# A change to a kernel

A Trainium2 kernel in Tile for eight cores. Each change is traced through the code before it is run; then its result is given, and at the end why.

## The inputs

From the reference program:

~~~python
kernel_name = 'mk_adaln_d1_jaxref_r8_c24b73'
~~~

The reference program's inputs, by name, type and shape, before any split over the cores:

~~~text
L0_attn_x: bfloat16 [4, 512, 256]
L0_attn_wq: bfloat16 [256, 256]
L0_attn_wk: bfloat16 [256, 256]
L0_attn_wv: bfloat16 [256, 256]
L0_attn_wo: bfloat16 [256, 256]
L0_ffn_gate_w: bfloat16 [32, 256]
L0_ffn_gate_up_proj: bfloat16 [32, 192, 256]
L0_ffn_down_proj: bfloat16 [32, 256, 96]
L0_ffn_shared_gate_w: bfloat16 [512, 256]
L0_ffn_shared_up_w: bfloat16 [512, 256]
L0_ffn_shared_down_w: bfloat16 [256, 512]
L0_ffn_shared_expert_gate_w: bfloat16 [1, 256]
L0_c: bfloat16 [4, 256]
L0_wmod: bfloat16 [256, 1536]
~~~

## The kernel

This version passes the check below.

~~~python
import concourse.bass as bass
import concourse.tile as tile
from concourse import mybir
from concourse.masks import make_identity
AF = mybir.ActivationFunctionType
ALU = mybir.AluOpType
AX = mybir.AxisListType
ET = mybir.EngineType
BF = mybir.dt.bfloat16
F32 = mybir.dt.float32
I32 = mybir.dt.int32
HEADROOM = 80.0
MAX_SPREAD = 148.0
FLAG_AT = 0.99
GROUPS = [list(range(8))]
def input_shard_spec():
    allc = ("core_a", "core_b", "hbm")
    return {
        "L0_attn_x": (("core_a", "core_b"), None, None),
        "L0_c": (("core_a", "core_b"), None),
        "L0_ffn_gate_up_proj": (allc, None, None),
        "L0_ffn_down_proj": (allc, None, None),
        "L0_ffn_shared_gate_w": (allc, None),
        "L0_ffn_shared_up_w": (allc, None),
        "L0_ffn_shared_down_w": (None, allc),
    }
def kernel(tc, ins, outs):
    nc = tc.nc
    x = ins["L0_attn_x"]
    wq, wk, wv, wo = (ins["L0_attn_w" + s] for s in "qkvo")
    gw = ins["L0_ffn_gate_w"]
    gu = ins["L0_ffn_gate_up_proj"]
    dn = ins["L0_ffn_down_proj"]
    sgw, suw, sdw = ins["L0_ffn_shared_gate_w"], ins["L0_ffn_shared_up_w"], ins["L0_ffn_shared_down_w"]
    segw = ins["L0_ffn_shared_expert_gate_w"]
    cin, wmod = ins["L0_c"], ins["L0_wmod"]
    out = outs[0]
    import contextlib
    with contextlib.ExitStack() as st:
        man = contextlib.ExitStack()
        man.enter_context(tc.manual_schedule(engines={ET.PE, ET.Activation, ET.DVE, ET.Pool}))
        cp = st.enter_context(tc.tile_pool(name="const", bufs=1))
        wp = st.enter_context(tc.tile_pool(name="work", bufs=2))
        pa = st.enter_context(tc.tile_pool(name="pacc", bufs=2, space=bass.MemoryType.PSUM))
        pt = st.enter_context(tc.tile_pool(name="ptp", bufs=2, space=bass.MemoryType.PSUM))
        pbig = contextlib.ExitStack()
        pb = pbig.enter_context(tc.tile_pool(name="pbig", bufs=2, space=bass.MemoryType.PSUM))
        def big(dt=F32):
            return pb.tile([128, 1024], dt, name="big", tag="big")
        def acc():
            return pa.tile([128, 512], F32, name="acc", tag="acc")
        def tp(shape, dt):
            return pt.tile(shape, dt, name="tp", tag="tp")
        x_sb = cp.tile([128, 4, 256], BF, name="x_sb")
        xv = x[0].rearrange("(t p) d -> p t d", p=128)
        nc.sync.dma_start(out=x_sb[:, 0:2], in_=xv[:, 0:2])
        nc.scalar.dma_start(out=x_sb[:, 2:4], in_=xv[:, 2:4])
        w_sb = {nm: cp.tile([128, 2, 256], BF, name="w_sb_" + nm) for nm in "kqvo"}
        def wload(eng, nm, w):
            eng.dma_start(out=w_sb[nm][:], in_=w.rearrange("(b p) i -> p b i", p=128))
        cT = cp.tile([128, 2], BF, name="cT")
        nc.scalar.dma_start(out=cT[:], in_=cin[0].rearrange("(k p) -> p k", p=128))
        wload(nc.sync, "k", wk)
        wload(nc.scalar, "q", wq)
        wm = cp.tile([128, 2, 1536], BF, name="wm")
        wmv = wmod.rearrange("(k p) j -> p k j", p=128)
        gu_sb = cp.tile([128, 6, 256], BF, name="gu_sb")
        nc.sync.dma_start(out=gu_sb[:], in_=gu.rearrange("e n d -> (e n) d").rearrange("(j p) d -> p j d", p=128))
        nc.sync.dma_start(out=wm[:, :, 0:512], in_=wmv[:, :, 0:512])
        nc.scalar.dma_start(out=wm[:, :, 512:1536], in_=wmv[:, :, 512:1536])
        wload(nc.sync, "v", wv)
        dn_sb = cp.tile([128, 4, 2, 96], BF, name="dn_sb")
        nc.sync.dma_start(out=dn_sb[:].rearrange("p e b f -> p (e b) f"),
                          in_=dn.rearrange("e n d -> (e n) d").rearrange("(j p) d -> p j d", p=128))
        sh_sb = cp.tile([128, 256], BF, name="sh_sb")
        nc.sync.dma_start(out=sh_sb[0:64], in_=sgw[:, :])
        nc.sync.dma_start(out=sh_sb[64:128], in_=suw[:, :])
        sd_sb = cp.tile([128, 2, 64], BF, name="sd_sb")
        nc.sync.dma_start(out=sd_sb[:], in_=sdw.rearrange("(b p) f -> p b f", p=128))
        gw_sb = cp.tile([33, 256], BF, name="gw_sb")
        nc.sync.dma_start(out=gw_sb[0:32], in_=gw[:, :])
        nc.sync.dma_start(out=gw_sb[32:33], in_=segw[:, :])
        wload(nc.sync, "o", wo)
        pid_sp = nc.sync.partition_id()
        own_sp = pid_sp % 2
        x_own = cp.tile([128, 2, 256], BF, name="x_own")
        nc.sync.dma_start(out=x_own[:], in_=x[0, bass.ds(own_sp * 256, 256), :].rearrange("(t p) d -> p t d", p=128))
        own_pe = nc.tensor.partition_id() % 2
        own_off = own_pe * 256
        wz = cp.tile([128, 512], BF, name="wz")
        ws = cp.tile([128, 1], F32, name="ws")
        wqT = cp.tile([128, 2, 16, 32], BF, name="wqT")
        wkT = cp.tile([128, 2, 16, 32], BF, name="wkT")
        identf = cp.tile([128, 128], F32, name="identf")
        ident = cp.tile([128, 128], BF, name="ident")
        mhalf = cp.tile([128, 4], F32, name="mhalf")
        ones16 = cp.tile([128, 1], F32, name="ones16")
        head = cp.tile([128, 1], F32, name="head")
        hmask = cp.tile([128, 4, 32], BF, name="hmask")
        bones = cp.tile([128, 80], F32, name="bones")
        bo4 = cp.tile([128, 4], F32, name="bo4")
        vaug = cp.tile([128, 4, 16, 17], BF, name="vaug")
        sel = cp.tile([33, 9, 128], BF, name="sel")
        modB = cp.tile([128, 6], F32, name="modB")
        gb = cp.tile([128, 256], F32, name="gb")
        gbr = cp.tile([128, 256], F32, name="gbr")
        gbm = cp.tile([128, 256], F32, name="gbm")
        gbn = cp.tile([128, 256], F32, name="gbn")
        screp = cp.tile([128, 2, 128], BF, name="screp")
        woT = cp.tile([128, 2, 256], BF, name="woT")
        gwf = cp.tile([33, 256], F32, name="gwf")
        gwT = cp.tile([128, 2, 33], F32, name="gwT")
        gs_sb = cp.tile([128, 4, 4, 128], BF, name="gs_sb")
        ds_sb = cp.tile([128, 4, 256], BF, name="ds_sb")
        mv = cp.tile([128, 4, 2], F32, name="mv")
        h_tok = cp.tile([128, 4, 256], BF, name="h_tok")
        rstd = cp.tile([128, 4], F32, name="rstd")
        vcp, acp, gcp = nc.vector.tensor_copy, nc.scalar.copy, nc.gpsimd.tensor_copy
        def warm(n, cols=512):
            p = pt.tile([128, 512], F32, name="tp", tag="tp")
            for _ in range(n):
                nc.tensor.matmul(p[:, 0:cols], wz[:, 0:128], wz[:, 0:cols], start=True, stop=True)
        nc.vector.memset(wz[:], 0.0)
        nc.scalar.activation(ws[:], wz[:, 0:1], AF.Tanh)
        make_identity(nc, identf[:])
        nc.gpsimd.memset(mhalf[:], -0.5)
        nc.gpsimd.memset(bones[:], 0.0)
        nc.gpsimd.memset(hmask[:], 0.0)
        warm(6)
        nc.vector.memset(wkT[:], 0.0)
        nc.vector.memset(wqT[:], 0.0)
        nc.vector.memset(sel[:], 0.0)
        qM = cp.tile([128, 2, 4, 4, 128], BF, name="qM")
        nc.vector.memset(qM[:, 1], 0.0)
        nc.gpsimd.memset(qM[:, 0, 2:4], 0.0)
        bst = [cp.tile([128, 6], F32, name=f"bst{i}") for i in range(4)]
        def bn(i):
            nc.vector.bn_stats(bst[i][:], x_sb[:, i, :])
        def aggr(i):
            nc.vector.bn_aggr(mv[:, i, :], bst[i][:])
        def rs(i):
            nc.vector.tensor_scalar(rstd[:, i:i + 2], mv[:, i:i + 2, 1], 1e-5, None, op0=ALU.add)
            nc.gpsimd.tensor_tensor(rstd[:, i:i + 2], rstd[:, i:i + 2], mhalf[:, 0:2], op=ALU.pow)
        def norm(i):
            nc.vector.tensor_scalar(h_tok[:, i, :], x_sb[:, i, :], mv[:, i, 0:1], rstd[:, i:i + 1],
                                    op0=ALU.subtract, op1=ALU.mult)
        def wtr(nm):
            p = tp([128, 2, 256], BF)
            for k in range(2):
                for b in range(2):
                    nc.tensor.transpose(p[:, k, b * 128:(b + 1) * 128], w_sb[nm][:, b, k * 128:(k + 1) * 128], ident[:])
            return p
        def wev(p, dst, padded, engs):
            for k in range(2):
                if padded:
                    engs[k](dst[:, k, :, 0:16], p[:, k, :].rearrange("p (h d) -> p h d", d=16))
                else:
                    engs[k](dst[:, k, :], p[:, k, :])
        bn(0)
        bn(1)
        vcp(ident[:], identf[:])
        aggr(0)
        aggr(1)
        bn(2)
        rs(0)
        bn(3)
        aggr(2)
        hc = cp.tile([128, 2], F32, name="hc")
        nc.vector.tensor_scalar(hc[:], cT[:], 0.5, None, op0=ALU.mult)
        aggr(3)
        thc = cp.tile([128, 2], F32, name="thc")
        nc.scalar.activation(thc[:], cT[:], AF.Tanh, scale=0.5)
        sc = cp.tile([128, 2], BF, name="sc")
        nc.vector.scalar_tensor_tensor(sc[:], thc[:], 1.0, hc[:], op0=ALU.add, op1=ALU.mult)
        rs(2)
        wev(wtr("k"), wkT, True, (acp, acp))
        nc.vector.tensor_reduce(ones16[:], identf[:, 16:128:32], axis=AX.X, op=ALU.add)
        nc.vector.tensor_reduce(bo4[:], identf[:].rearrange("p (g r) -> p g r", g=4)[:, :, 0:16], axis=AX.X, op=ALU.add)
        wev(wtr("q"), wqT, True, (acp, acp))
        norm(0)
        norm(1)
        modA = cp.tile([128, 4], F32, name="modA")
        pmA = tp([128, 4], F32)
        for q in range(2):
            for b in range(2):
                for k in range(2):
                    nc.tensor.matmul(pmA[:, 2 * q + b:2 * q + b + 1], wm[:, k, q * 256 + b * 128:q * 256 + b * 128 + 128],
                                     sc[:, k:k + 1], start=k == 0, stop=k == 1)
        vcp(modA[:, 0:2], pmA[:, 0:2])
        nc.vector.tensor_scalar(modA[:, 2:4], pmA[:, 2:4], 1.0, None, op0=ALU.add)
        norm(2)
        norm(3)
        nc.vector.tensor_scalar(head[:], ones16[:], HEADROOM, None, op0=ALU.mult)
        vcp(hmask[:, :, 16], bo4[:])
        vcp(bones[:].rearrange("p (b r) -> p b r", r=20)[:, :, 0:4], bo4[:].unsqueeze(1).to_broadcast([128, 4, 4]))
        mine = cp.tile([128, 3, 2, 2, 128], BF, name="mine")
        mine_ds = cp.tile([128, 1280], BF, name="mine_ds")
        every = cp.tile([128, 8, 3 * 512], BF, name="every")
        every_ds = cp.tile([128, 8, 1280], BF, name="every_ds")
        every_d = every_ds[:, :, 0:768]
        every_s = every_ds[:, :, 768:1280]
        def gutr(k):
            p = pa.tile([128, 768], BF, name="acc", tag="acc")
            for j in range(6):
                nc.tensor.transpose(p[:, j * 128:(j + 1) * 128], gu_sb[:, j, k * 128:(k + 1) * 128], ident[:])
            return p[:].rearrange("p (e g f c) -> p g f e c", e=4, g=2, f=3)
        def guev(p, k, g, cpy):
            cpy(mine[:, :, g, k, :].rearrange("p f (e c) -> p f e c", e=4), p[:, g])
        def spread(f, dst, src):
            with tc.collective(replica_groups=GROUPS, shared_outs=[dst[:]], sems=1, stream="w%d" % f) as cc:
                (recv,) = cc.sems
                inc = cc.remote_dma_broadcast_einops(dst[:], src, remote_sem=recv, repeat="R p f -> S p R f")
                cc.wait_inc(recv, inc, acquire=[dst[:]])
        hT = cp.tile([128, 2, 512], BF, name="hT")
        hp = [pb.tile([128, 512], BF, name="big", tag="big") for _ in range(2)]
        def htr(i):
            for k in range(2):
                nc.tensor.transpose(hp[k][:, i * 128:(i + 1) * 128], h_tok[:, i, k * 128:(k + 1) * 128], ident[:])
        wvT = cp.tile([128, 2, 256], BF, name="wvT")
        dcp = cp.tile([128, 2, 3, 4, 32], BF, name="dcp")
        gp0 = gutr(0)
        htr(0)
        htr(1)
        guev(gp0, 0, 0, acp)
        guev(gp0, 0, 1, acp)
        htr(2)
        htr(3)
        nc.vector.tensor_scalar(hT[:, 0, :], hp[0][:], modA[:, 2:3], modA[:, 0:1], op0=ALU.mult, op1=ALU.add)
        nc.scalar.activation(hT[:, 1, :], hp[1][:], AF.Identity, scale=modA[:, 3:4], bias=modA[:, 1:2])
        hold = {}
        pmS = cp.tile([128, 6], F32, name="pmS")
        def mod_a(qi):
            misc, q = hold["misc"], (3, 4, 2)[qi]
            for b in range(2):
                for k in range(2):
                    nc.tensor.matmul(misc[:, 2 * qi + b:2 * qi + b + 1], wm[:, k, q * 256 + b * 128:q * 256 + b * 128 + 128],
                                     sc[:, k:k + 1], start=k == 0, stop=k == 1)
        def mod_ev():
            vcp(pmS[:], hold["misc"][:, 0:6])
        def gwt_pe():
            p = hold["gwt"] = tp([128, 2, 33], F32)
            for k in range(2):
                nc.tensor.transpose(p[:, k, :], gwf[:, k * 128:(k + 1) * 128], identf[0:33, 0:33])
        def gwt_dve():
            vcp(gwT[:], hold["gwt"][:])
        def gb_pe():
            p = hold["gb"] = tp([128, 256], F32)
            for k in range(2):
                nc.tensor.matmul(p[:], screp[:, k, :], wm[:, k, 1280:1536], start=k == 0, stop=k == 1)
        def gb_act():
            acp(gbr[:], hold["gb"][:])
        def mod_dve():
            sg = cp.tile([128, 2], F32, name="sga")
            mg = cp.tile([128, 2], F32, name="mga")
            src = pmS[:, 4:6]
            nc.vector.tensor_scalar(sg[:], src, 0.0, 2.0, op0=ALU.is_ge, op1=ALU.mult)
            nc.vector.tensor_scalar(mg[:], src, 0.25, None, op0=ALU.max)
            vcp(modB[:, 0:2], pmS[:, 0:2])
            nc.vector.scalar_tensor_tensor(mg[:], src, -1.0, mg[:], op0=ALU.mult, op1=ALU.max)
            nc.vector.tensor_scalar(modB[:, 2:4], pmS[:, 2:4], 1.0, None, op0=ALU.add)
            nc.vector.scalar_tensor_tensor(modB[:, 4:6], sg[:], -1.0, mg[:], op0=ALU.add, op1=ALU.mult)
            for b in range(2):
                nc.vector.tensor_scalar(w_sb["o"][:, b, :], w_sb["o"][:, b, :], modB[:, 4 + b:5 + b], None, op0=ALU.mult)
        gp1 = gutr(1)
        pwv = wtr("v")
        guev(gp1, 1, 0, vcp)
        guev(gp1, 1, 1, vcp)
        wev(pwv, wvT, False, (vcp, vcp))
        nc.gpsimd.memset(vaug[:, :, :, 16:17], 1.0)
        spread(0, every, mine[:].rearrange("p f g k c -> p (f g k c)"))
        kT = cp.tile([128, 4, 512], BF, name="kT")
        qT = cp.tile([128, 4, 256], BF, name="qT")
        kab = cp.tile([128, 4], F32, name="kab")
        ksum = cp.tile([128, 4], F32, name="ksum")
        qab = cp.tile([128, 4, 256], BF, name="qab")
        ubd = cp.tile([128, 4, 128], BF, name="ubd")
        def kproj(b, p):
            for k in range(2):
                nc.tensor.matmul(p, wkT[:, k, 4 * b:4 * b + 4, :].rearrange("p h d -> p (h d)"), hT[:, k, :], start=k == 0, stop=k == 1)
        def kevac(b, p, on_act):
            if on_act:
                nc.scalar.activation(kT[:, b, :], p, AF.Identity, bias=ones16[:], accum_out=ksum[:, b:b + 1])
            else:
                nc.vector.tensor_scalar(kT[:, b, :], p, ones16[:], 0.0, op0=ALU.add, op1=ALU.add, accum_out=ksum[:, b:b + 1])
        def kmax_r(b):
            nc.vector.tensor_reduce(kab[:, b:b + 1], kT[:, b, :], axis=AX.X, op=ALU.max, apply_absolute_value=True)
        def kmax_u(b):
            nc.vector.tensor_scalar(ubd[:, b, :], hmask[:].rearrange("p g r -> p (g r)"), kab[:, b:b + 1], -1.0, op0=ALU.mult, op1=ALU.mult)
        def kmax(b):
            kmax_r(b)
            kmax_u(b)
        pq = {}
        def qproj(b, slot):
            for k in range(2):
                nc.tensor.matmul(pq[b], wqT[:, k, 4 * b:4 * b + 4, :].rearrange("p h d -> p (h d)"),
                                 hT[:, k, bass.ds(own_off, 256)], start=slot == 0 and k == 0, stop=k == 1, skip_group_check=True)
        def qabs(b, src, n=1):
            nc.scalar.activation(qab[:, b:b + n, :].rearrange("p b q -> p (b q)"), src, AF.Abs)
        def bound(b):
            nc.tensor.matmul(pq[b], ubd[:, b, :], qab[:, b, :], start=False, stop=True, skip_group_check=True)
        def vproj(i2):
            p = tp([128, 2, 256], F32)
            for j in range(2):
                i = 2 * i2 + j
                for k in range(2):
                    nc.tensor.matmul(p[:, j, :], hT[:, k, i * 128:(i + 1) * 128], wvT[:, k, :], start=k == 0, stop=k == 1)
            return p
        def vevac(i2, p, cpy):
            cpy(vaug[:, 2 * i2:2 * i2 + 2, :, 0:16], p[:].rearrange("p t (h d) -> p t h d", d=16))
        units = [(t, b, gp) for t in range(2) for b in range(4) for gp in range(2)]
        sbuf = {}
        pv = {}
        def masked(u):
            return u >= 4
        def qmask(t, b, cpy=gcp, gs=range(4)):
            for g in gs:
                cpy(qM[32 * g:32 * g + 32, t, b, g, :], qT[32 * g:32 * g + 32, b, t * 128:(t + 1) * 128])
        def scores(u, s):
            t, b, gp = units[u]
            for kt in range(4):
                if masked(u):
                    nc.tensor.matmul(s[:, kt * 256:(kt + 1) * 256], kT[:, b, kt * 128:(kt + 1) * 128],
                                     qM[:, t, b, 2 * gp:2 * gp + 2, :].rearrange("p g q -> p (g q)"), start=True, stop=True)
                    continue
                for j in range(2):
                    g = 2 * gp + j
                    nc.tensor.matmul(s[:, j * 512 + kt * 128:j * 512 + (kt + 1) * 128],
                                     kT[32 * g:32 * g + 32, b, kt * 128:(kt + 1) * 128],
                                     qT[32 * g:32 * g + 32, b, t * 128:(t + 1) * 128], start=True, stop=True)
        def weigh(u, s, pr):
            nc.scalar.activation(pr[:], s[:], AF.Exp)
        def values(u, pr):
            t, b, gp = units[u]
            for j in range(2):
                h = 4 * b + 2 * gp + j
                for kt in range(4):
                    o = kt * 256 + j * 128 if masked(u) else j * 512 + kt * 128
                    nc.tensor.matmul(pv[t][:, h * 17:h * 17 + 17], pr[:, o:o + 128], vaug[:, kt, h, :], start=kt == 0, stop=kt == 3)
        prs = {}
        def expo(u):
            prs[u] = wp.tile([128, 1024], BF, name="pr", bufs=10)
            weigh(u, sbuf[u], prs[u])
        def snext(u, busy=0):
            sbuf[u] = big()
            if busy:
                nc.tensor.matmul(sbuf[u][:, 0:busy], wz[:, 0:128], wz[:, 0:busy], start=True, stop=True)
            scores(u, sbuf[u])
        def dum(t):
            if t not in pv:
                pv[t] = acc()
            for _ in range(2):
                nc.tensor.matmul(pv[t][:, 272:512], wz[:, 0:128], wz[:, 0:240], start=True, stop=True)
        def val(u):
            if units[u][0] not in pv:
                pv[units[u][0]] = acc()
            values(u, prs[u])
        def unit(u):
            expo(u)
            if u + 2 < len(units):
                snext(u + 2)
            val(u)
        def qevac(b, on_act=False):
            if on_act:
                nc.scalar.activation(qT[:, b, :], pq[b], AF.Identity, bias=head[:])
            else:
                nc.vector.tensor_scalar(qT[:, b, :], pq[b], head[:], None, op0=ALU.add)
        bonesv = bones[:, 0:64].rearrange("p (b h) -> p b h", h=16)
        kbd = cp.tile([128, 4, 16], BF, name="kbd")
        kmean = cp.tile([128, 4], F32, name="kmean")
        nmx = cp.tile([16, 1], F32, name="nmx")
        bnd = cp.tile([1, 1], F32, name="bnd")
        flag = cp.tile([1, 1], I32, name="flag")
        def check_a(part):
            if part == 0:
                nc.vector.tensor_scalar(kmean[:], ksum[:], 0.0, None, op0=ALU.max)
                nc.vector.scalar_tensor_tensor(kmean[:], ksum[:], -1.0, kmean[:], op0=ALU.mult, op1=ALU.max)
            else:
                nc.vector.scalar_tensor_tensor(kmean[:], kmean[:], 1.0 / 512.0, kab[:], op0=ALU.mult, op1=ALU.add)
                nc.vector.scalar_tensor_tensor(kbd[:], bonesv, 1.0 / MAX_SPREAD, kmean[:].unsqueeze(2).to_broadcast([128, 4, 16]), op0=ALU.mult, op1=ALU.mult)
        def check_b():
            pc = hold["misc"]
            for b in range(4):
                nc.tensor.matmul(pc[0:16, 256:512], kbd[:, b], qab[:, b, :], start=b == 0, stop=b == 3)
        def check_m():
            nc.vector.tensor_reduce(nmx[:], hold["misc"][0:16, 256:512], axis=AX.X, op=ALU.max)
        def check_c():
            nc.tensor.transpose(hold["misc"][0:1, 16:32], nmx[:], identf[0:16, 0:16])
        def check_d():
            nc.vector.tensor_reduce(bnd[:], hold["misc"][0:1, 16:32], axis=AX.X, op=ALU.max)
            nc.vector.tensor_scalar(flag[:], bnd[:], FLAG_AT, None, op0=ALU.is_gt)
        def rest_a_pe():
            pd = hold["pd"] = tp([128, 768], BF)
            for f in range(3):
                for b in range(2):
                    nc.tensor.transpose(pd[:, f * 256 + b * 128:f * 256 + (b + 1) * 128], dcp[:, b, f].rearrange("p e c -> p (e c)"), ident[:])
        def rest_a_dve():
            vcp(mine_ds[:, 0:768], hold["pd"][:])
        def rest_b_pe():
            ps = hold["ps"] = tp([128, 512], BF)
            for k in range(2):
                nc.tensor.transpose(ps[:, k * 128:(k + 1) * 128], sh_sb[:, k * 128:(k + 1) * 128], ident[:])
            for b in range(2):
                for a in range(2):
                    nc.tensor.transpose(ps[64 * a:64 * a + 64, 256 + b * 128:256 + (b + 1) * 128], sd_sb[:, b, :], ident[:])
        def rest_b_dve():
            vcp(mine_ds[:, 768:1280], hold["ps"][:])
        def wo_pe():
            hold["wo"] = wtr("o")
        def wo_dve():
            wev(hold["wo"], woT, False, (vcp, vcp))
        def gate_b():
            nc.gpsimd.tensor_scalar(gbn[:], gbr[:], 0.0, 2.0, op0=ALU.is_ge, op1=ALU.mult)
            nc.gpsimd.tensor_scalar(gbn[:], gbn[:], -1.0, None, op0=ALU.add)
            nc.gpsimd.tensor_tensor(gbm[:], gbr[:], gbn[:], op=ALU.mult)
            nc.gpsimd.tensor_scalar(gbm[:], gbm[:], 0.25, None, op0=ALU.max)
            nc.gpsimd.tensor_tensor(gb[:], gbm[:], gbn[:], op=ALU.mult)
        for b in range(2):
            gcp(dcp[:, b], dn_sb[:, :, b, :].rearrange("p e (f c) -> p f e c", f=3))
        nc.gpsimd.tensor_copy(gwf[:], gw_sb[:])
        gcp(screp[:], sc[:].unsqueeze(2).to_broadcast([128, 2, 128]))
        def kp(b):
            pk = tp([128, 512], F32)
            kproj(b, pk[:])
            return pk
        pk0 = kp(0)
        q0 = acc()
        pq[0] = q0[:, 0:256]
        qproj(0, 0)
        pk1 = kp(1)
        q1 = acc()
        pq[1] = q1[:, 0:256]
        qproj(1, 0)
        kevac(0, pk0[:], True)
        qabs(0, pq[0])
        kmax(0)
        pk2 = kp(2)
        kevac(1, pk1[:], True)
        qabs(1, pq[1])
        bound(0)
        qevac(0)
        kmax(1)
        kevac(2, pk2[:], True)
        pv0_ = vproj(0)
        snext(0)
        snext(1)
        vevac(0, pv0_, acp)
        q2 = acc()
        pq[2], pq[3] = q2[:, 0:256], q2[:, 256:512]
        qproj(2, 0)
        qproj(3, 1)
        bound(1)
        pk3 = kp(3)
        kmax_r(2)
        qevac(1)
        kmax_u(2)
        expo(0)
        qabs(2, q2[:], 2)
        snext(2)
        kevac(3, pk3[:], False)
        bound(2)
        qevac(2)
        qmask(0, 2)
        qmask(1, 0)
        kmax_r(3)
        check_a(0)
        kmax_u(3)
        check_a(1)
        rest_a_pe()
        expo(1)
        snext(3)
        hold["misc"] = acc()
        pv1_ = vproj(1)
        for qi in range(3):
            mod_a(qi)
        bound(3)
        qevac(3)
        qmask(0, 3, vcp, (0, 1))
        qmask(0, 3, gcp, (2, 3))
        for b in range(1, 4):
            qmask(1, b)
        expo(2)
        snext(4)
        vevac(1, pv1_, vcp)
        check_b()
        check_m()
        expo(3)
        snext(5)
        check_c()
        check_d()
        expo(4)
        snext(6)
        expo(5)
        nmz = cp.tile([128, 2, 4, 4, 32], BF, name="nmz")
        keep = cp.tile([128, 1], F32, name="keep")
        fl = nc.values_load(flag[0:1, 0:1], engines=[ET.PE, ET.DVE, ET.Activation], skip_runtime_bounds_check_because="0/1 from is_gt, only compared")
        with tc.If(fl > 0), nc.allow_low_precision(reason="the row max may be rounded to bf16"):
            nc.vector.memset(nmz[:], 0.0)
            nc.vector.tensor_scalar(keep[:], ones16[:], -1.0, 1.0, op0=ALU.mult, op1=ALU.add)
            for t in range(2):
                for b in range(4):
                    for g in range(4):
                        s = sbuf[5 + g // 2][:, 512 * (g % 2):512 * (g % 2) + 512]
                        nc.tensor.matmul(s, qT[32 * g:32 * g + 16, b, t * 128:(t + 1) * 128], kT[32 * g:32 * g + 16, b, :], start=True, stop=True)
                        nc.vector.tensor_reduce(nmz[:, t, b, g, 16:17], s, axis=AX.X, op=ALU.max, negate=True)
            for t in range(2):
                for b in range(4):
                    s = sbuf[5 + b % 2][:, 0:128]
                    nc.tensor.matmul(s, nmz[:, t, b].rearrange("p g r -> p (g r)"), ident[:], start=True, stop=True)
                    nc.vector.scalar_tensor_tensor(qT[:, b, t * 128:(t + 1) * 128], qT[:, b, t * 128:(t + 1) * 128], keep[:], s,
                                                   op0=ALU.mult, op1=ALU.add)
            for t in range(2):
                for b in range(4):
                    if t or b > 1:
                        qmask(t, b, vcp)
            for u in range(6):
                scores(u, sbuf[6 - u % 2])
                weigh(u, sbuf[6 - u % 2], prs[u])
            scores(6, sbuf[6])
        gcp(sel[0:32, 0:8].rearrange("p r (e f) -> p (r e) f", f=32), ident[0:32, 0:32].unsqueeze(2).to_broadcast([32, 32, 32]))
        nc.gpsimd.memset(sel[32:33, 8], 1.0)
        def relayout(a):
            esv = every_s.rearrange("p (s a) f -> p a s f", a=2)
            gcp(gs_sb[:, :, :, 64 * a:64 * a + 64], esv[:, a, :, 0:256].rearrange("p s (c f) -> p s c f", f=64))
            gcp(ds_sb[64 * a:64 * a + 64], esv[64 * a:64 * a + 64, a, :, 256:512])
        x1 = [cp.tile([128, 256], F32, name=f"x1_{t}") for t in range(2)]
        state = [{}, {}]
        def wtile(t, shape, dt, nm):
            state[t][nm] = wp.tile(shape, dt, name=nm)
            return state[t][nm]
        def dve0(t):
            pvv = pv[t][:, 0:272].rearrange("p (h d) -> p h d", d=17)
            rz = wtile(t, [128, 16, 1], F32, "rz")
            nc.vector.reciprocal(rz[:], pvv[:, :, 16:17])
            at = wtile(t, [128, 16, 16], BF, "at")
            nc.vector.tensor_tensor(at[:], pvv[:, :, 0:16], rz[:].to_broadcast([128, 16, 16]), op=ALU.mult)
        def pe0(t):
            p = state[t]["p"] = tp([128, 2, 128], BF)
            for k in range(2):
                nc.tensor.transpose(p[:, k, :], state[t]["at"][:].rearrange("p h d -> p (h d)")[:, k * 128:(k + 1) * 128], ident[:])
        def dve1(t):
            vcp(wtile(t, [128, 2, 128], BF, "atT")[:], state[t]["p"][:])
        def pe1(t):
            p = state[t]["p"] = tp([128, 256], F32)
            for k in range(2):
                nc.tensor.matmul(p[:], state[t]["atT"][:, k, :], woT[:, k, :], start=k == 0, stop=k == 1)
        def dve2(t):
            nc.vector.tensor_tensor(x1[t][:], state[t]["p"][:], x_own[:, t, :], op=ALU.add)
            b6 = wtile(t, [128, 6], F32, "b6")
            mv2 = wtile(t, [128, 2], F32, "mv2")
            nc.vector.bn_stats(b6[:], x1[t][:])
            nc.vector.bn_aggr(mv2[:], b6[:])
            rs2 = wtile(t, [128, 1], F32, "rs2")
            nc.vector.tensor_scalar(rs2[:], mv2[:, 1:2], 1e-5, None, op0=ALU.add)
            nc.gpsimd.tensor_tensor(rs2[:], rs2[:], mhalf[:, 0:1], op=ALU.pow)
        def dve3(t):
            h2 = wtile(t, [128, 256], F32, "h2")
            nc.vector.tensor_scalar(h2[:], x1[t][:], state[t]["mv2"][:, 0:1], state[t]["rs2"][:], op0=ALU.subtract, op1=ALU.mult)
        def pe3(t):
            p = state[t]["p"] = tp([128, 2, 128], F32)
            for k in range(2):
                nc.tensor.transpose(p[:, k, :], state[t]["h2"][:, k * 128:(k + 1) * 128], identf[:])
        def dve4(t):
            p = state[t]["p"]
            h2T = wtile(t, [128, 2, 128], BF, "h2T")
            h2Tf = wtile(t, [128, 2, 128], F32, "h2Tf")
            for k in range(2):
                if t:
                    nc.scalar.activation(h2Tf[:, k, :], p[:, k, :], AF.Identity, scale=modB[:, 2 + k:3 + k], bias=modB[:, k:k + 1])
                else:
                    nc.vector.tensor_scalar(h2Tf[:, k, :], p[:, k, :], modB[:, 2 + k:3 + k], modB[:, k:k + 1], op0=ALU.mult, op1=ALU.add)
            (acp if t else vcp)(h2T[:], h2Tf[:])
        def pe4(t):
            pl = state[t]["p"] = tp([128, 33], F32)
            for k in range(2):
                nc.tensor.matmul(pl[:], state[t]["h2Tf"][:, k, :], gwT[:, k, :], start=k == 0, stop=k == 1)
        def dve5a(t):
            pl = state[t]["p"]
            m8 = wtile(t, [128, 8], F32, "m8")
            nc.vector.max(m8[:], pl[:, 0:32])
            nm = wtile(t, [128, 1], F32, "nm")
            nc.vector.tensor_scalar(nm[:], m8[:, 0:1], -0.5 if t else -1.0, None, op0=ALU.mult)
        def dve5b(t):
            pl, m8, nm = state[t]["p"], state[t]["m8"], state[t]["nm"]
            ex = wtile(t, [128, 32], F32, "ex")
            z = wtile(t, [128, 1], F32, "z")
            tg = wtile(t, [128, 1], F32, "tg")
            if t:
                nc.scalar.activation(ex[:], pl[:, 0:32], AF.Tanh, scale=0.5, bias=nm[:])
                dn1 = wtile(t, [128, 32], F32, "dn1")
                nc.vector.tensor_scalar(dn1[:], ex[:], -1.0, 1.0, op0=ALU.mult, op1=ALU.add)
                nc.vector.reciprocal(dn1[:], dn1[:])
                nc.vector.scalar_tensor_tensor(ex[:], ex[:], 1.0, dn1[:], op0=ALU.add, op1=ALU.mult, accum_out=z[:])
            else:
                nc.scalar.activation(ex[:], pl[:, 0:32], AF.Exp, bias=nm[:], accum_out=z[:])
            nc.scalar.activation(tg[:], pl[:, 32:33], AF.Tanh, scale=0.5)
            em = wtile(t, [128, 32], F32, "em")
            s4 = wtile(t, [128, 1], F32, "s4")
            nc.vector.scalar_tensor_tensor(em[:], pl[:, 0:32], m8[:, 3:4], ex[:], op0=ALU.is_ge, op1=ALU.mult, accum_out=s4[:])
            den = wtile(t, [128, 1], F32, "den")
            nc.vector.tensor_scalar(den[:], z[:], 1e-20, s4[:], op0=ALU.mult, op1=ALU.add)
            nc.vector.reciprocal(den[:], den[:])
            cb = wtile(t, [128, 33], BF, "cb")
            nc.vector.tensor_scalar(cb[:, 32:33], tg[:], 1.0, 0.5, op0=ALU.add, op1=ALU.mult)
            nc.vector.tensor_scalar(cb[:, 0:32], em[:], den[:], None, op0=ALU.mult)
        def pe5(t):
            p = state[t]["p"] = tp([33, 128], BF)
            nc.tensor.transpose(p[:], state[t]["cb"][:], ident[:])
        def dve6(t):
            vcp(wtile(t, [33, 128], BF, "cbT")[:], state[t]["p"][:])
        def w_pe(t, c):
            if "wt" not in state[t]:
                wtile(t, [128, 9, 128], BF, "wt")
            r0, n = 4 * c, (4, 4, 1)[c]
            p = state[t]["wp", c] = tp([128, n, 128], F32)
            for r in range(n):
                nc.tensor.matmul(p[:, r, :], sel[:, r0 + r, :], state[t]["cbT"][:], start=True, stop=True)
        def w_ev(t, c):
            r0, n = 4 * c, (4, 4, 1)[c]
            acp(state[t]["wt"][:, r0:r0 + n, :], state[t]["wp", c][:])
        gus, hhs = {}, {}
        y = {}
        def gate_up(t, gi):
            f, half = gi // 2, gi % 2
            h2T = state[t]["h2T"]
            gus[t, gi] = [pm.tile([128, 512], F32, name="gu", tag="gu") for _ in range(2)]
            for g in range(2):
                s = gus[t, gi][g]
                for r4 in range(4):
                    for k in range(2):
                        if gi < 6:
                            lw = every[:, half * 4 + r4, f * 512 + (2 * g + k) * 128:f * 512 + (2 * g + k + 1) * 128]
                        else:
                            lw = gs_sb[:, r4, 2 * k + g, :]
                        nc.tensor.matmul(s[:, r4 * 128:(r4 + 1) * 128], lw, h2T[:, k, :], start=k == 0, stop=k == 1)
        aas, bbs = {}, {}
        def silu(t, gi):
            aas[t, gi] = wp.tile([128, 512], BF, name="aa", bufs=3)
            nc.scalar.activation(aas[t, gi][:], gus[t, gi][0][:], AF.Silu)
        def glu_b(t, gi):
            bbs[t, gi] = wp.tile([128, 512], BF, name="bb", bufs=3)
            nc.vector.tensor_tensor(bbs[t, gi][:], aas[t, gi][:], gus[t, gi][1][:], op=ALU.mult)
        def glu_h(t, gi):
            half = gi % 2
            wt = state[t]["wt"]
            hh = wp.tile([128, 4, 128], BF, name="hh", bufs=3)
            wsl = wt[:, half * 4:half * 4 + 4, :] if gi < 6 else wt[:, 8:9, :].to_broadcast([128, 4, 128])
            nc.vector.tensor_tensor(hh[:], bbs[t, gi][:].rearrange("p (r q) -> p r q", r=4), wsl, op=ALU.mult)
            hhs[t, gi] = hh
        def down(t, gi):
            f, half = gi // 2, gi % 2
            if t not in y:
                y[t] = acc()
            for r4 in range(4):
                rw = every_d[:, half * 4 + r4, f * 256:(f + 1) * 256] if gi < 6 else ds_sb[:, r4, :]
                nc.tensor.matmul(y[t][:, 0:256], hhs[t, gi][:, r4, :], rw, start=(gi == 0 and r4 == 0), stop=(gi == 6 and r4 == 3))
        def finish(t):
            yo = wp.tile([128, 256], F32, name="yo")
            nc.vector.tensor_tensor(yo[:], y[t][:, 0:256], gb[:], op=ALU.mult)
            om = cp.tile([128, 256], BF, name=f"om{t}")
            nc.vector.tensor_tensor(om[:], yo[:], x1[t][:], op=ALU.add)
            oe = cp.tile([128, 8, 256], BF, name=f"oe{t}")
            with tc.collective(replica_groups=GROUPS, shared_outs=[oe[:]], sems=1, stream="o%d" % t) as cc:
                (recv,) = cc.sems
                inc = cc.remote_dma_broadcast_einops(oe[:], om[:], remote_sem=recv, repeat="R p f -> S p R f")
                cc.wait_inc(recv, inc, acquire=[oe[:]])
            nc.sync.dma_start(out=out.rearrange("b s d -> (b s) d").rearrange("(r a p) d -> a p r d", r=8, a=2, p=128)[t], in_=oe[:])
        def run(t, *fs):
            for f in fs:
                f(t)
        snext(7)
        expo(6)
        mod_ev()
        mod_dve()
        rest_a_dve()
        for u in range(3):
            val(u)
        snext(8)
        expo(7)
        for u in range(3, 6):
            val(u)
        rest_b_pe()
        rest_b_dve()
        spread(1, every_ds, mine_ds[:])
        snext(9)
        expo(8)
        val(6)
        val(7)
        dve0(0)
        gwt_pe()
        gwt_dve()
        wo_pe()
        snext(10)
        expo(9)
        wo_dve()
        snext(11)
        expo(10)
        run(0, pe0, dve1, pe1, dve2, dve3)
        snext(12)
        expo(11)
        val(8)
        val(9)
        snext(13)
        expo(12)
        run(0, pe3, dve4)
        val(10)
        snext(14)
        expo(13)
        val(11)
        run(0, pe4, dve5a)
        snext(15)
        expo(14)
        dve5b(0)
        val(12)
        val(13)
        expo(15)
        pbig.close()
        pm = st.enter_context(tc.tile_pool(name="pmoe", bufs=4, space=bass.MemoryType.PSUM, reuse_waits="tile"))
        gate_up(0, 0)
        run(0, pe5, dve6)
        val(14)
        val(15)
        relayout(0)
        silu(0, 0)
        gate_up(0, 1)
        w_pe(0, 0)
        w_ev(0, 0)
        w_pe(0, 1)
        w_ev(0, 1)
        silu(0, 1)
        dve0(1)
        glu_b(0, 0)
        glu_h(0, 0)
        run(1, pe0, dve1)
        w_pe(0, 2)
        w_ev(0, 2)
        gb_pe()
        gb_act()
        gate_b()
        G = [(t, g) for t in range(2) for g in range(7)]
        chain = {0: (pe1, dve2), 1: (dve3, pe3, dve4), 2: (pe4, dve5a), 3: (dve5b,), 4: (pe5, dve6),
                 5: (lambda t: w_pe(t, 0), lambda t: w_ev(t, 0), lambda t: w_pe(t, 1), lambda t: w_ev(t, 1)),
                 6: (lambda t: w_pe(t, 2), lambda t: w_ev(t, 2))}
        for i, (t, g) in enumerate(G):
            if i + 2 < len(G):
                gate_up(*G[i + 2])
                silu(*G[i + 2])
            if i + 1 < len(G):
                glu_b(*G[i + 1])
                if i != 6:
                    glu_h(*G[i + 1])
            down(t, g)
            run(1, *chain.get(i, ()))
            if i == 6:
                glu_h(*G[i + 1])
            if i == 1:
                relayout(1)
            if g == 6:
                finish(t)
        man.close()
~~~

## The check

Each version is built for the chip and then run in the instruction-level simulator with its race detector on. The run must end, and the outputs must be finite and agree with the reference within bounds. A version can fail by a data race, a semaphore race, a deadlock, NaN or inf, wrong values, a read of memory that it has not written, or a refusal by the build. The simulator fills memory that was never written with NaN and refuses most reads of bytes that still belong to an earlier tile. Tile gives a tile its slot at its first write; tiles of one tag take their slots in the order in which the code first writes them, while other ready work may be reordered; a deadlock over slots is found when the kernel is built.

## Change 1, to the kernel above

~~~diff
--- before.py
+++ after.py
@@ -686,37 +686,37 @@
         val(6)
         val(7)
         dve0(0)
-        gwt_pe()
-        gwt_dve()
-        wo_pe()
         snext(10)
         expo(9)
+        wo_pe()
         wo_dve()
         snext(11)
         expo(10)
-        run(0, pe0, dve1, pe1, dve2, dve3)
+        run(0, pe0, dve1)
+        val(8)
         snext(12)
         expo(11)
-        val(8)
+        run(0, pe1, dve2, dve3)
         val(9)
         snext(13)
         expo(12)
-        run(0, pe3, dve4)
         val(10)
+        gwt_pe()
+        gwt_dve()
         snext(14)
         expo(13)
+        run(0, pe3, dve4)
         val(11)
-        run(0, pe4, dve5a)
         snext(15)
         expo(14)
-        dve5b(0)
         val(12)
-        val(13)
+        run(0, pe4, dve5a, dve5b)
         expo(15)
         pbig.close()
         pm = st.enter_context(tc.tile_pool(name="pmoe", bufs=4, space=bass.MemoryType.PSUM, reuse_waits="tile"))
         gate_up(0, 0)
         run(0, pe5, dve6)
+        val(13)
         val(14)
         val(15)
         relayout(0)
~~~

### Trace

1. Hunk, in diff order:
   - `gwt_pe()`, `gwt_dve()` move from before `snext(10)` to after `val(10)`: tag `tp`, `gwT`.
   - `wo_pe()` moves after `expo(9)`, beside `wo_dve()`: tag `tp`, `woT`.
   - The run of `pe0, dve1, pe1, dve2, dve3` splits; `pe1, dve2, dve3` follow `expo(11)`: tag `tp`, `atT`, `x1`, `h2`.
   - `val(8)` moves before `snext(12)`: tag `acc` through `pv[1]`, and `prs[8]`.
   - `pe3, dve4` move after `expo(13)`; `pe4, dve5a, dve5b` follow `val(12)`.
   - `val(13)` moves after `run(0, pe5, dve6)`. No shape, dtype or index changes.

2. Does `gwT` still have a writer before its first reader? The reader is `pe4`: `gwT[:, k, :]`. `gwt_dve()` stands after `val(10)`, and `pe4` after `val(12)`. Its source `gwf` is filled by `nc.gpsimd.tensor_copy(gwf[:], gw_sb[:])` far earlier. `pe4(1)` comes later still.

3. `woT` is read by `pe1`. `wo_dve()` follows `expo(9)` and `pe1(0)` follows `expo(11)`, so it is written first. `wtr("o")` reads `w_sb["o"]` after `mod_dve()` scaled it.

4. `tp` has two slots. New order of first writes from the last unchanged ones:
   - pd, pv1_, ps, wo, p(pe0), p(pe1), gwt, p(pe3), pl(pe4), p(pe5), w_pe 0, w_pe 1.
   - Each must wait for the readers of the tile whose slot it takes. ps and wo take the slots of pd and pv1_, read by `rest_a_dve()` and `vevac(1, ...)`; from pe0 on it is the tile two earlier. pe0 waits for ps, read by `rest_b_dve()`. pe1 waits for wo, read by `wo_dve()`. gwt waits for p(pe0), read by `dve1`. pe3 waits for p(pe1), read by `dve2`. pl waits for gwt, read by `gwt_dve()`. p(pe5) waits for p(pe3), read by `dve4`. w_pe 0 waits for pl, whose last reader is the `em` line of `dve5b`.
   - Every awaited reader is written earlier in the code, so no slot loop forms. `state[0]["p"]` is overwritten only after its own consumer was traced, and `hold["gwt"]` is a separate name.

5. `acc` has two slots, in the order q0, q1, q2, misc, pv[0], pv[1], y[0], y[1]. `val(8)` is the first write of pv[1] and takes misc's slot. misc's last readers are `check_d()` and `mod_ev()`, both before `val(0)`. `dve0(0)` reads pv[0], which is the other bank, so earlier `val(8)` writes do not share a bank with it. y[0] waits for `dve0(0)`, y[1] for `dve0(1)`; both precede.

6. Can the moved `val` calls spoil accumulation? `values` runs each head's four matmuls in a row with `start=kt == 0`. The Trainium skill's PSUM page says such a start clears bits over the bank, not data. Each head's group is complete before the next starts, and heads use disjoint 17-column ranges. The order 8, 9, ..., 15 is kept; finished sums stay. `dve0(1)` still follows `val(15)`.

7. `pr` has ten slots. `expo(10)` needs `val(0)`, `expo(15)` needs `val(5)`; all of 0 to 7 are issued before `snext(10)`. `val(8)` after `expo(10)` has `prs[8]` from `expo(8)`. `val(13)` after `pbig.close()` reads `prs[13]`, SBUF in `wp`, and writes pv[1] in `pa`; neither belongs to the closed pool.

8. `big` pairs: `snext(10)` needs `expo(8)`, `snext(12)` needs `expo(10)`, `snext(15)` needs `expo(13)`. All are already issued at those points. `gate_up(0, 0)` still follows `expo(15)`, the last reader of the closed pool.

9. Could the ordered engine queues close a ring? The tightest place is ACT: `expo(14)`, then the Exp of `dve5b(0)`, then `expo(15)`. That Exp needs `nm` from DVE and pl from PE. pl follows `snext(15)` and `val(12)`, which need `expo(13)` and `expo(12)`, and `dve4`, which needs `pe3`. None needs `expo(15)`. On Pool, the pow of `dve2(0)` precedes `relayout(0)`, as `dve3` needs. PE's `pe5` waits for `cb`, whose inputs (the Exp and Tanh) precede `expo(15)` on ACT. No ring.

10. `dve5a` and `dve5b` adjacent: `nm` is written on DVE and read on ACT, while `m8` passes DVE to DVE. The Vector engine page warns that a same-engine read after a write needs a wait; both are tile dependencies, which the framework tracks across the code order. `h2T` from `dve4(0)` still precedes `gate_up(0, 0)`.

11. Forecast: a pure reordering whose producers all stay ahead of consumers. The riskiest new access is `val(8)` claiming misc's bank sooner, closed by `mod_ev()` standing before `val(0)`. A pass is expected.

Verdict before the run: it passes the check (chance of passing: 95 in 100).

### Result

The version passed the check.

## Why change 1 passed

A near version read memory that it had not written, or went out of bounds:

~~~text
concourse.bass_interp.WorkerFailure: Worker process crashed during simulation: 2 (exit code 1), 3 (exit code 1), 4 (exit code 1), 5 (exit code 1), 7 (exit code 1), 8 (exit code 1)
Worker 2 raised RuntimeError: Attempt to read data for psum tensor acc_805 (id: 37) accessed memory that's potentially conflicting with
- acc_328 (line 51, id: 13)
(The other workers' errors are in this exception's `raised`, and on stderr.)
~~~

From that version to this one:

~~~diff
--- before.py
+++ after.py
@@ -717,4 +717,5 @@
         gate_up(0, 0)
         run(0, pe5, dve6)
+        val(13)
         val(14)
         val(15)
~~~

The easiest break was the move of `val(13)`: the change takes it from before `expo(15)` and must write it again after `run(0, pe5, dve6)`. Unit 13 is t=1, b=2, gp=1, so `values` fills heads 10 and 11, columns 170 to 203 of `pv[1]`. `dve0(1)` reads `pv[t][:, 0:272]`, all sixteen heads. The new line `val(13)` stands before `val(14)`, `val(15)` and `dve0(1)`, so every column is written. `prs[13]` still holds the weights: `expo(13)` filled it, and 16 units over ten slots reuse only the slots of units 0 to 5.

The near version differs by that one line alone. Without it, columns 170 to 203 of `pv[1]` have no writer. Counted by tag, `pv[1]` takes the slot that `gp1`, `q1` and `misc` held before. `misc` was written in columns 0:6, 16:32 and 256:512, so columns 170 to 203 last held `q1`, which `qproj` wrote in columns 0:256.

The message fits: a PSUM tile `acc_805` was read where bytes conflict with `acc_328`. These are `pv[1]` and the older `q1`: counted from 1 in the order in which the code makes its PSUM tiles, they are numbers 37 and 13, the ids in the message. The message names no reading line. The rule, that most reads of bytes still belonging to an earlier tile are refused, comes from the check's statement, and the message shows such a refusal.

On a chip. No chip run of this version is shown, and a pass in the simulator leaves that open.

The trace in hindsight. Step 6 decided it: "The order 8, 9, ..., 15 is kept" and "`dve0(1)` still follows `val(15)`" account for all eight units of `pv[1]`, and step 7 shows `prs[13]` alive. Step 11 ranked `val(8)` riskiest; the near run instead points to the omission of `val(13)`, which step 6 covers only as part of the range.

Step 5 begins its `acc` order at `q0`, after the two `gutr` tiles; that leaves `pv[1]` on `misc`'s slot all the same.

The pass settles, for the simulator, the slot and queue-ring doubts of steps 4, 5, 8 and 9. No step rested on left-out lines.

To carry over. When calls that each fill some columns of a shared PSUM tile are moved, list the calls in the new order and check that every column the later whole-tile read covers still has a writer before it.
